# A change to a kernel

A Trainium2 kernel in Tile. Each change is traced through the code before it is run; then its result is given, and at the end why.

## The inputs

From the reference program:

~~~python
kernel_name = 'mk_xattn_seq_d1_seqx_r4_c0a098'
~~~

The reference program's inputs, by name, type and shape:

~~~text
x: float32 [2, 1024, 256]
ctx_768: float32 [2, 154, 192]
L0_xattn_ln1_g: float32 [256]
L0_xattn_ln1_b: float32 [256]
L0_xattn_ln2_g: float32 [256]
L0_xattn_ln2_b: float32 [256]
L0_xattn_ln3_g: float32 [256]
L0_xattn_ln3_b: float32 [256]
L0_xattn_sa_wq: float32 [256, 1024]
L0_xattn_sa_wk: float32 [256, 1024]
L0_xattn_sa_wv: float32 [256, 1024]
L0_xattn_sa_wo: float32 [1024, 256]
L0_xattn_sa_bo: float32 [256]
L0_xattn_ca_wq: float32 [256, 1024]
L0_xattn_ca_wk: float32 [192, 1024]
L0_xattn_ca_wv: float32 [192, 1024]
L0_xattn_ca_wo: float32 [1024, 256]
L0_xattn_ca_bo: float32 [256]
L0_xattn_ff_w1: float32 [256, 2048]
L0_xattn_ff_b1: float32 [2048]
L0_xattn_ff_w2: float32 [1024, 256]
L0_xattn_ff_b2: float32 [256]
~~~

## The kernel

This version passes the check below.

~~~python
from contextlib import ExitStack
import concourse.bass as bass
import concourse.tile as tile
from concourse import mybir
from concourse.masks import make_identity
from concourse._compat import with_exitstack
F32 = mybir.dt.float32
AF = mybir.ActivationFunctionType
ALU = mybir.AluOpType
AX = mybir.AxisListType
P = 128
EPS = 1e-5
@with_exitstack
def tile_transformer_block(ctx: ExitStack, tc: tile.TileContext, a: dict, out: bass.AP):
    nc = tc.nc
    x, cond = a["x"], a["ctx_768"]
    w = {k[len("L0_xattn_"):]: v for k, v in a.items() if k.startswith("L0_xattn_")}
    B, S, D = x.shape
    T, DC = cond.shape[1:]
    DA = w["sa_wq"].shape[1]
    DF = w["ff_w2"].shape[0]
    DH = 64
    NPAIR = DA // (2 * DH)
    HP = NPAIR // 2
    NT = S // P
    GT = 4
    NG = NT // GT
    NC = D // P
    HR = P // 2
    NH = D // HR
    CC = DC // 2
    KP = T // 2
    KB = 32
    NB = -(-T // KB)
    VC = 2 * P
    HB = 512
    QG = 2 * KB
    TP = NB * KB
    NM = P // QG
    QH = S // 2
    GH = QH // QG
    NK = HB // KB
    TG = HB // T
    NF = DF // P
    SH = GH // 2
    TF = 2
    LAG = SH // 2
    scale = DH ** -0.5
    const = ctx.enter_context(tc.tile_pool(name="const", bufs=1))
    one = ctx.enter_context(tc.tile_pool(name="one", bufs=1))
    wpool = ctx.enter_context(tc.tile_pool(name="w", bufs=1))
    p2 = ctx.enter_context(tc.tile_pool(name="p2", bufs=2))
    small = ctx.enter_context(tc.tile_pool(name="small", bufs=4))
    pt_ = ctx.enter_context(tc.tile_pool(name="pt", bufs=2))
    pp_ = ctx.enter_context(tc.tile_pool(name="pp", bufs=6))
    ps_s = ctx.enter_context(tc.tile_pool(name="ps_s", bufs=2, space=bass.MemoryType.PSUM))
    ps_m = ctx.enter_context(tc.tile_pool(name="ps_m", bufs=2, space=bass.MemoryType.PSUM))
    ps_o = ctx.enter_context(tc.tile_pool(name="ps_o", bufs=2, space=bass.MemoryType.PSUM))
    def mm_tile(name):
        return ps_m.tile([P, HB], F32, tag="mm", name=name)
    def sum_tile(name):
        return ps_o.tile([P, HB], F32, tag="po", name=name)
    xt = {
        (b, g): const.tile([P, GT, D], F32, tag=f"x{b}{g}", name=f"x{b}{g}")
        for b in range(B) for g in range(NG)
    }
    def load_x(queue, b, t):
        queue.dma_start(
            out=xt[b, t // GT][:, t % GT:t % GT + 2, :],
            in_=x[b, t * P:(t + 2) * P, :].rearrange("(t p) d -> p t d", p=P),
        )
    names = ["ln1_g", "ln1_b", "ln2_g", "ln2_b", "ln3_g", "ln3_b", "ff_b1"]
    twice = names[:4]
    n_of = {n: w[n].shape[0] // (HR if n in twice else P) for n in names}
    n_rows = sum(n_of.values())
    cols = const.tile([P, n_rows], F32, tag="cols", name="cols")
    row_of, r = {}, 0
    for n in names:
        k = n_of[n]
        row_of[n] = r
        if n.startswith("ln1"):
            n_cols = r + k
        r += k
    rows = pp_.tile([n_rows - n_cols, P], F32, tag="P", name="rows")
    for t in range(0, NT // 2, 2):
        load_x(nc.sync, 0, t)
        load_x(nc.scalar, 0, NT // 2 + t)
    for n in names[:2]:
        for r0 in range(0, P, HR):
            (nc.scalar if n == names[0] else nc.sync).dma_start(
                out=cols[r0:r0 + HR, row_of[n]:row_of[n] + NH],
                in_=w[n].rearrange("(r p) -> p r", p=HR),
            )
    bias = {}
    def load_bias(n):
        bias[n] = one.tile([P, D], F32, tag="bias", name=n)
        nc.sync.dma_start(out=bias[n], in_=w[n].partition_broadcast(P))
    def load_rows(pool, tag, name, src, p, queue=nc.sync):
        c = src.shape[0] // p
        t = pool.tile([p, c, src.shape[1]], F32, tag=tag, name=name)
        queue.dma_start(out=t, in_=src.rearrange("(c p) f -> p c f", p=p))
        return t
    def load_slice(name, c0, n, p):
        own = w[name][:, c0:c0 + n]
        if p != HR:
            return load_rows(wpool, name[3:], f"{name}_{c0}", own, p)
        t = wpool.tile(
            [P, NH, n], F32, tag=name[3:], name=f"{name}_{c0}", bufs=2 if name[3:] == "wq" else 1)
        for r0 in range(0, P, HR):
            nc.sync.dma_start(out=t[r0:r0 + HR], in_=own.rearrange("(c p) f -> p c f", p=HR))
        return t
    wsl, wo = {}, {}
    def load_weights(kind, pr, what):
        if kind == "sa" or what == "q" or what == "k":
            wsl[kind, pr, what] = load_slice(
                f"{kind}_w{what}", pr * P, P, HR if kind == "sa" or what == "q" else CC)
        elif pr % 2 == 0:
            wsl[kind, pr, what] = load_slice(f"{kind}_w{what}", pr * P, VC, CC)
    def load_out(kind):
        wo[kind] = load_rows(const, "wo", kind + "_wo", w[kind + "_wo"], P)
    def load_ahead_parts():
        wo["sa"] = const.tile([P, NPAIR, D], F32, tag="wo", name="sa_wo")
        def tile_of_x(t):
            nc.sync.dma_start(
                out=xt[B - 1, t // GT][:, t % GT, :], in_=x[B - 1, t * P:(t + 1) * P, :])
        def chunk(i):
            nc.sync.dma_start(out=wo["sa"][:, i, :], in_=w["sa_wo"][i * P:(i + 1) * P, :])
        pieces = ([lambda t=t: tile_of_x(t) for t in tile_order("sa")]
                  + [lambda i=i: chunk(i) for i in range(NPAIR)])
        slots = [u * 2 * SH + n for u in range(1, HP + 1) for n in (0, 1, 4, 5)]
        return dict(zip(slots, pieces))
    for what in "qkv":
        load_weights("sa", 0, what)
    for n in names[2:]:
        own = rows[row_of[n] - n_cols:row_of[n] - n_cols + n_of[n], :]
        p = HR if n in twice else P
        for f in range(0, P, p):
            nc.sync.dma_start(out=own[:, f:f + p], in_=w[n].rearrange("(r p) -> r p", p=p))
    cn = []
    for b in range(B):
        cn.append(pp_.tile([KP, 2, DC], F32, tag="P", name=f"cn{b}"))
        nc.sync.dma_start(out=cn[b], in_=cond[b].rearrange("(t p) d -> p t d", p=KP))
    load_bias("sa_bo")
    power = const.tile([P, 2], F32, tag="power", name="power")
    nc.gpsimd.memset(power, -0.5)
    ident = const.tile([P, P], F32, tag="ident", name="ident")
    make_identity(nc, ident)
    ctxT = const.tile([CC, 2, B * TP], F32, tag="ctxT", name="ctxT")
    nc.gpsimd.memset(ctxT, 0.0)
    def turn_rows():
        pt = spare["bank"]("p_rows")
        nc.tensor.transpose(
            pt[:, :n_rows - n_cols], rows, ident[:n_rows - n_cols, :n_rows - n_cols]
        )
        return lambda: nc.scalar.copy(cols[:, n_cols:], pt[:, :n_rows - n_cols])
    def turn_context(b):
        pc = spare["bank"](f"pc{b}")
        for c in range(2):
            for i in range(2):
                nc.tensor.transpose(
                    pc[:CC, c * T + i * KP:c * T + (i + 1) * KP],
                    cn[b][:, i, c * CC:(c + 1) * CC], ident[:KP, :KP],
                )
        return lambda: nc.scalar.copy(
            ctxT[:, :, b * TP:b * TP + T], pc[:CC, :2 * T].rearrange("p (c k) -> p c k", c=2)
        )
    hT, vs, qk, oT = {}, {}, {}, {}
    spare = {"bank": mm_tile, "out": mm_tile}
    added = set()
    def norm_pieces(kind, b, first=False):
        ln = {"sa": "ln1", "ca": "ln2", "ff": "ln3"}[kind]
        g0, b0 = row_of[ln + "_g"], row_of[ln + "_b"]
        st = {}
        nh = NC if kind == "ff" else NH
        order = tile_order(kind)
        def stats(t):
            if t == 0:
                st["hT"] = hT[kind, b] = p2.tile(
                    [P, nh, NC * S // nh], F32, tag="hT", name=f"hT_{ln}_{b}")
            if t % 2 == 0:
                st["mv", t] = small.tile([P, 2, 2], F32, tag="mv", name=f"mv_{ln}_{b}_{t}")
            s6 = small.tile([P, 6], F32, tag="st", name=f"st_{ln}_{b}_{t}")
            nc.vector.bn_stats(s6, xt[b, order[t] // GT][:, order[t] % GT, :])
            nc.vector.bn_aggr(st["mv", t // 2 * 2][:, t % 2, :], s6)
        def deviation(t):
            mv = st["mv", t]
            var = small.tile([P, 2], F32, tag="var", name=f"var_{ln}_{b}_{t}")
            (nc.vector if first else nc.gpsimd).tensor_scalar(
                var, mv[:, :, 1], EPS, 1.0, op0=ALU.add, op1=ALU.mult
            )
            rstd = small.tile([P, 2], F32, tag="rstd", name=f"rstd_{ln}_{b}_{t}")
            nc.gpsimd.tensor_tensor(rstd, var, power, ALU.pow)
            st["rstd", t] = rstd
        def normalize(t):
            rstd = st["rstd", t]
            off = small.tile([P, 2], F32, tag="off", name=f"off_{ln}_{b}_{t}")
            nc.vector.scalar_tensor_tensor(
                off, st["mv", t][:, :, 0], -1.0, rstd, op0=ALU.mult, op1=ALU.mult
            )
            pool, tag = (one, "xn") if narrow(kind, b) and not first else (pp_, "P")
            xn = pool.tile([P, nh, 2, D // nh], F32, tag=tag, name=f"xn_{ln}_{b}_{t}")
            st["xn", t] = xn
            for i in range(2):
                xs = xt[b, order[t + i] // GT][:, order[t + i] % GT, :]
                xs, own = xs.rearrange("p (c d) -> p c d", c=nh), xn[:, :, i, :]
                if kind == "ca" and not narrow(kind, b) or first and i == 1:
                    nc.gpsimd.tensor_scalar(
                        own, xs, rstd[:, i:i + 1], off[:, i:i + 1], op0=ALU.mult, op1=ALU.add)
                else:
                    nc.scalar.activation(
                        own, xs, AF.Identity, bias=off[:, i:i + 1], scale=rstd[:, i:i + 1])
        def turn(t):
            n = 2 if first else 1
            bank = mm_tile if first and t == 2 else spare["bank"]
            ph = [bank(f"ph_{ln}_{b}_{t}_{i}") for i in range(n)]
            for i in range(2 * D // P):
                nc.tensor.transpose(
                    ph[i * n * P // (2 * D)][:, i % (2 * D // P // n) * P:][:, :P],
                    st["xn", t].rearrange("p c i d -> p (c i d)")[:, i * P:(i + 1) * P], ident)
            def store():
                k = NC * 2 * P // nh
                for c in range(nh):
                    own = st["hT"][:, c, t // 2 * k:(t // 2 + 1) * k]
                    turned = ph[c * n // nh][:, c % (nh // n) * k:][:, :k]
                    gain, shift = cols[:, g0 + c:g0 + c + 1], cols[:, b0 + c:b0 + c + 1]
                    if first and c < nh // 2:
                        nc.vector.tensor_scalar(
                            own, turned, gain, shift, op0=ALU.mult, op1=ALU.add
                        )
                    else:
                        nc.scalar.activation(own, turned, AF.Identity, bias=shift, scale=gain)
            return store
        return (
            [lambda t=t: stats(t) for t in range(NT)],
            *([lambda t=t, f=f: f(t) for t in range(0, NT, 2)] for f in (deviation, normalize, turn)),
        )
    def tile_order(kind):
        if kind == "ff":
            return list(range(NT))
        return [t for i in range(NT // 2) for t in (i, NT // 2 + i)]
    def narrow(kind, b):
        return kind == "sa" or kind == "ca" and b < B - 1
    def add_biases(kind, b):
        bo = {"sa": "sa_bo", "ca": "ca_bo", "ff": "ff_b2"}[kind]
        def add(t):
            xs = xt[b, t // GT][:, t % GT, :]
            nc.gpsimd.tensor_tensor(xs, xs, bias[bo], ALU.add)
        later.extend(lambda t=t: add(t) for t in range(NT))
        if b == B - 1 and kind != "ff":
            later.append(lambda: load_bias({"sa": "ca_bo", "ca": "ff_b2"}[kind]))
    def norm_beside(kind, b):
        after = {"sa": None, "ca": "sa", "ff": "ca"}[kind]
        stats, deviation, normalize, turn = norm_pieces(kind, b)
        n = 1 if narrow(kind, b) else 2
        lag = {}
        for fns, first in ((turn, 3), (stats, 0), (deviation, 1), (normalize, 2)):
            for i, fn in enumerate(fns):
                t = i if fns is stats else 2 * i + 1
                lag.setdefault(first + t // n, []).append((fn, fns is turn))
        for k in range(NT // n + 3):
            tiles = tile_order(kind)[k * n:(k + 1) * n]
            needs = [(after, b, half, t) for half in range(2) for t in tiles if after]
            def step(fns=lag[k]):
                done = [fn() for fn, _ in fns]
                return next((fn for fn in done if fn), None)
            side.append((any(turns for _, turns in lag[k]), needs, step))
        if not narrow(kind, b):
            side.append((False, (), lambda: add_biases(kind, b)))
    def two_banks(name):
        return [mm_tile(f"{name}_{r}") for r in range(2)]
    def project_both(pq, wt, h, m, t0=0, n=S // 2, at=0):
        for c in range(NH):
            for f in range(0, P, m):
                for r in range(2):
                    own = slice(r * HR, (r + 1) * HR)
                    nc.tensor.matmul(
                        pq[r][f:f + m, at:at + n], lhsT=wt[own, c, f:f + m],
                        rhs=h[own, c, t0:t0 + n], start=(c == 0), stop=(c == NH - 1),
                        tile_position=(r * HR, f),
                    )
    def take_both(dst, pq, mul=None, t0=0, n=S // 2, shared=False):
        for r in range(2):
            k0, own = r * S // 2 + t0, pq[r][:, :n]
            if mul is not None:
                if shared and r:
                    nc.vector.tensor_scalar(
                        dst[:, k0:k0 + n], own, mul, 1.0, op0=ALU.mult, op1=ALU.mult)
                else:
                    nc.scalar.activation(dst[:, k0:k0 + n], own, AF.Copy, scale=mul)
                continue
            dk = dst.rearrange("p (h n j) -> p n h j", h=2, j=KB)[:, k0 // QG:(k0 + n) // QG]
            own = own.rearrange("p (n h j) -> p n h j", h=2, j=KB)
            if shared and r:
                nc.vector.tensor_copy(dk, own)
            else:
                nc.scalar.copy(dk, own)
    def project_self_values(v, pv, wt, h, i0, n, soon):
        for i in range(i0, i0 + n):
            for c in range(NH):
                for r in range(2):
                    own = slice(r * HR, (r + 1) * HR)
                    nc.tensor.matmul(
                        pv[r][:, i * P:(i + 1) * P], lhsT=h[own, c, i * P:(i + 1) * P],
                        rhs=wt[own, c, :], start=(c == 0), stop=(c == NH - 1),
                        tile_position=(r * HR, 0),
                    )
        def store():
            tiles = [slice(r * GT + i0, r * GT + i0 + n) for r in range(2)]
            for r in range(2):
                nc.scalar.copy(
                    v[:, tiles[r], 0, :],
                    pv[r][:, i0 * P:(i0 + n) * P].rearrange("p (t d) -> p t d", d=P))
            if i0 + n == GT:
                move()
        def other_half():
            nc.sync.dma_start(out=v[:QG, :, 1, :], in_=v[QG:, :, 0, :])
            nc.sync.dma_start(out=v[QG:, :, 1, :], in_=v[:QG, :, 0, :])
        def move():
            if soon:
                other_half()
            else:
                later.append(other_half)
        return store
    def costing(n, fn):
        fn.banks = n
        return fn
    def self_unit(b, pr):
        qk["sa", b, pr] = (
            p2.tile([P, S], F32, tag="QT", name=f"q_sa{b}_{pr}"),
            p2.tile([P, S], F32, tag="KT", name=f"k_sa{b}_{pr}"),
            pt_.tile([P, NT, 2, P], F32, tag="V", name=f"v_sa{b}_{pr}"),
        )
    def self_queries(b, pr, m=KB, t0=0):
        pq = two_banks(f"pq_sa{b}_{pr}")
        project_both(pq, wsl["sa", pr, "q"], hT["sa", b], m, t0, S // 2 - t0)
        return lambda: take_both(qk["sa", b, pr][0], pq, scale, t0, S // 2 - t0)
    def self_pieces(b, pr, parts=1):
        def q():
            self_unit(b, pr)
            return self_queries(b, pr)
        def k():
            pk = two_banks(f"pk_sa{b}_{pr}")
            project_both(pk, wsl["sa", pr, "k"], hT["sa", b], KB)
            return lambda: take_both(qk["sa", b, pr][1], pk)
        return [costing(2, q), costing(2, k)] + value_pieces(b, pr, parts)
    def value_pieces(b, pr, parts, soon=True):
        n = GT // parts
        return [
            costing(2, lambda i=i: project_self_values(
                qk["sa", b, pr][2], two_banks(f"pv_sa{b}_{pr}_{i}"), wsl["sa", pr, "v"],
                hT["sa", b], i * n, n, soon))
            for i in range(parts)
        ]
    def out_piece(kind, b, half, t):
        o = oT[kind, b, half]
        py = spare["out"](f"py_{kind}{b}_{half}_{t}")
        for i in range(HP):
            nc.tensor.matmul(
                py[:, :D], lhsT=o[:, i, t * P:(t + 1) * P], rhs=wo[kind][:, half * HP + i, :],
                start=(i == 0), stop=(i == HP - 1),
            )
        xs = xt[b, t // GT][:, t % GT, :]
        def add():
            nc.vector.tensor_tensor(xs, py[:, :D], xs, ALU.add)
            added.add((kind, b, half, t))
        add.adds = True
        return add
    def scores(u, q, k, g):
        sc = ps_s.tile([P, 2, HB], F32, tag="s", name=f"s_{u}")
        for a4 in range(4):
            a2, h = divmod(a4, 2)
            for j in range(2):
                r = slice(j * DH, (j + 1) * DH)
                c = g * QG + a2 * KB
                nc.tensor.matmul(
                    sc[a4 * KB:(a4 + 1) * KB, j, :], lhsT=q[r, c:c + KB],
                    rhs=k[r, h * HB:(h + 1) * HB], start=True, stop=True,
                    tile_position=(j * DH, a4 * KB),
                )
        return sc
    def exponents(u, sc, st, i):
        pr = pp_.tile([P, 2, HB], F32, tag="P", name=f"p_{u}")
        for j in range(2):
            nc.scalar.activation(
                pr[:, j, :], sc[:, j, :], AF.Exp, bias=st[:, 0, 0, i, j:j + 1],
                accum_out=st[:, 0, 1, i, j:j + 1],
            )
        return pr
    def exchange(st):
        for a4 in range(4):
            o4 = a4 ^ 1
            nc.sync.dma_start(
                out=st[a4 * KB:(a4 + 1) * KB, 1], in_=st[o4 * KB:(o4 + 1) * KB, 0]
            )
    def join(u, st):
        dd = small.tile([P, 2, 4], F32, tag="dd", name=f"dd_{u}")
        neg = st[:, :, 0].rearrange("p s i j -> p s (i j)")
        nc.gpsimd.tensor_tensor(dd[:, 0, :], neg[:, 1, :], neg[:, 0, :], ALU.subtract)
        nc.gpsimd.tensor_tensor(dd[:, 1, :], neg[:, 0, :], neg[:, 1, :], ALU.subtract)
        nc.gpsimd.tensor_scalar(dd, dd, 0.0, 1.0, op0=ALU.min, op1=ALU.mult)
        ee = small.tile([P, 2, 4], F32, tag="ee", name=f"ee_{u}")
        nc.scalar.activation(ee, dd, AF.Exp)
        zz = small.tile([P, 2, 4], F32, tag="zz", name=f"zz_{u}")
        nc.gpsimd.tensor_tensor(zz, ee, st[:, :, 1].rearrange("p s i j -> p s (i j)"), ALU.mult)
        den = small.tile([P, 4], F32, tag="den", name=f"den_{u}")
        nc.gpsimd.tensor_tensor(den, zz[:, 0, :], zz[:, 1, :], ALU.add)
        return ee, den
    def weigh(po, v, pT, t):
        for e in range(2):
            for a2 in range(2):
                r = slice(a2 * QG, (a2 + 1) * QG)
                n = 2 * t + (e ^ a2)
                for j in range(2):
                    nc.tensor.matmul(
                        po[a2][j * DH:(j + 1) * DH, :QH // 2],
                        lhsT=v[r, t, e, j * DH:(j + 1) * DH], rhs=pT[r, j * NK + n, :],
                        start=(t == 0 and e == 0), stop=(t == NT - 1 and e == 1),
                        tile_position=(a2 * QG, j * DH),
                    )
    work, outs = [], []
    side, lates = [], []
    drain = []
    stores, adds = [], []
    later = []
    def run(piece):
        done = piece()
        if done is not None:
            (adds if getattr(done, "adds", False) else stores).append(done)
    def flush(queue):
        for fn in queue:
            fn()
        queue.clear()
    def run_work(n, n_side, bank=None, n_sum=0):
        while n > 0 and work:
            n -= work[0].banks
            run(work.pop(0))
        for _ in range(min(n_side, len(side))):
            needs_bank, needs, fn = side[0]
            if needs_bank and not bank and n <= 0 or not added.issuperset(needs):
                break
            if needs_bank and not bank:
                n -= 1
            spare["bank"] = bank or mm_tile
            run(fn)
            side.pop(0)
        for i in range(min(max(n, 0) + n_sum, len(outs))):
            spare["out"] = mm_tile if i < n else sum_tile
            run(outs.pop(0))
    def out_pieces(kind, b, half, tiles):
        outs.extend(lambda t=t: out_piece(kind, b, half, t) for t in tiles)
    units = [(b, pr) for b in range(B) for pr in range(NPAIR)]
    NU = len(units)
    SA = 2 * SH * NU
    joins, groups, halves = [], [], {}
    def scale_groups(u, st, members):
        ee, den = join(u, st)
        def reciprocals():
            rd = small.tile([P, 4], F32, tag="rd", name=f"rd_{u}")
            nc.vector.reciprocal(rd, den)
            for i, pr in enumerate(members):
                for j in range(2):
                    c = 2 * i + j
                    nc.gpsimd.tensor_scalar(
                        pr[:, j, :], pr[:, j, :], rd[:, c:c + 1], ee[:, 0, c:c + 1],
                        op0=ALU.mult, op1=ALU.mult,
                    )
                groups.append(pr)
        return reciprocals
    def turn_groups(p):
        h, g = divmod(p, SH)
        if g == 0:
            halves[h] = pt_.tile([P, 2 * NK, QH // 2], F32, tag="pT", name=f"pT_{h}")
        for i in range(2):
            c = (2 * g + i) * KB
            nc.vector.transpose(
                halves[h][:, :, c:c + KB], groups.pop(0).rearrange("p j (n k) -> p (j n) k", k=KB)
            )
    def self_values(h, part):
        b, pr = units[h // 2]
        if part == 0:
            bank = sum_tile if h < 2 * NU - 1 else mm_tile
            halves[h, "po"] = [bank(f"po_{h}_{a2}") for a2 in range(2)]
            if pr % HP == 0 and h % 2 == 0:
                oT["sa", b, pr // HP] = pt_.tile([P, HP, S], F32, tag="oT", name=f"o_sa{b}_{pr}")
        po = halves[h, "po"]
        for t in range(NT // 2 * part, NT // 2 * (part + 1)):
            weigh(po, qk["sa", b, pr][2], halves[h], t)
        if part == 0:
            return None
        dst = oT["sa", b, pr // HP][:, pr % HP, (h % 2) * QH:(h % 2 + 1) * QH]
        def store():
            for a2 in range(2):
                nc.scalar.copy(
                    dst.rearrange("p (g a i) -> p g a i", a=2, i=KB)[:, :, a2, :],
                    po[a2][:, :QH // 2].rearrange("p (g i) -> p g i", i=KB),
                )
        return store
    def self_first(p):
        b, pr = units[p // (2 * SH)]
        g = p % (2 * SH)
        q, k, _ = qk["sa", b, pr]
        st = small.tile([P, 2, 2, 2, 2], F32, tag="st8", name=f"st_{p}")
        sc = [scores(f"{p}_{i}", q, k, 2 * g + i) for i in range(2)]
        for i in range(2):
            nc.vector.tensor_reduce(st[:, 0, 0, i, :], sc[i], AX.X, ALU.max, negate=True)
        def then():
            members = [exponents(f"{p}_{i}", sc[i], st, i) for i in range(2)]
            late = scale_groups(*joins.pop(0)) if joins else None
            exchange(st)
            joins.append((p, st, members))
            return late
        return then
    held = []
    def self_beside(ui):
        parts = 2 if 0 < ui < HP else 1
        nxt = self_pieces(*units[ui + 1], parts) if ui + 1 < NU else cross_pieces(*units[0])
        if ui + 1 < NU:
            work.extend(nxt)
        else:
            work.extend(nxt[:1])
            held.extend(nxt[1:])
        if ui >= HP:
            ob, oh = divmod((ui - HP) // HP, 2)
            t0 = (ui % HP) * 2
            out_pieces("sa", ob, oh, tile_order("ca")[t0:t0 + 2])
        if ui == 1:
            norm_beside("sa", 1)
        if ui in (HP, HP + 2):
            add_biases("sa", (ui - HP) // 2)
        if ui == NPAIR + 1:
            norm_beside("ca", 0)
    def load_ahead(p):
        ui, n = divmod(p, 2 * SH)
        for what in "qkv":
            at = {"q": 2, "k": 3, "v": 2 * SH - 1}[what] + 3 * (ui == 0 and what != "v")
            if n != at:
                continue
            if ui + 2 < NU:
                load_weights("sa", units[ui + 2][1], what)
            elif ui + 2 == NU or what == "q":
                load_weights("ca", units[ui + 2 - NU][1], what)
        if p in (SA - 3, SA - 2):
            load_weights("ca", units[p - SA + 4][1], "kq"[p - SA + 3])
    CG = [(t, min(TG, NT - t)) for t in range(0, NT, TG)]
    CA = len(CG) * NU
    crossed, pTc = {}, {}
    def cross_queries(b, pr, m=P, bank=mm_tile):
        q = qk["ca", b, pr, "q"] = p2.tile([P, S], F32, tag="QT", name=f"q_ca{b}_{pr}")
        pq = [bank(f"pq_ca{b}_{pr}_{r}") for r in range(2)]
        project_both(pq, wsl["ca", pr, "q"], hT["ca", b], m)
        return lambda: take_both(q, pq, scale)
    def cross_keys(b, pr, bank=mm_tile):
        k = qk["ca", b, pr, "k"] = p2.tile([P, S], F32, tag="KT", name=f"k_ca{b}_{pr}")
        pk = bank(f"pk_ca{b}_{pr}")
        for c in range(2):
            nc.tensor.matmul(
                pk[:, :T], lhsT=wsl["ca", pr, "k"][:, c, :],
                rhs=ctxT[:, c, b * TP:b * TP + T], start=(c == 0), stop=(c == 1),
            )
        return lambda: nc.scalar.copy(k[:, :T], pk[:, :T])
    def context_values(b, pr):
        v = vs["ca", b, pr // 2] = pt_.tile([P, NM + 2, VC], F32, tag="V", name=f"v_ca{b}_{pr}")
        nc.vector.memset(v[:, NM:, :], 0.0)
        pv = mm_tile(f"pv_ca{b}_{pr}")
        for n, k0 in enumerate((0, TP - P)):
            for c in range(2):
                nc.tensor.matmul(
                    pv[:, n * VC:(n + 1) * VC], lhsT=ctxT[:, c, b * TP + k0:b * TP + k0 + P],
                    rhs=wsl["ca", pr, "v"][:, c, :], start=(c == 0), stop=(c == 1),
                )
        last = P // KB - 1
        def store():
            for n in range(NM):
                own = slice(n * QG, (n + 1) * QG)
                nc.scalar.copy(v[own, n, :], pv[own, :VC])
            nc.scalar.copy(v[last * KB:, NM + last % 2, :], pv[last * KB:, VC:])
            later.insert(0, lambda: [
                nc.sync.dma_start(
                    out=v[(1 - n) * QG:(2 - n) * QG, n, :], in_=v[n * QG:(n + 1) * QG, n, :])
                for n in range(NM)
            ])
            later.insert(1, lambda: [
                nc.sync.dma_start(
                    out=v[a4 * KB:(a4 + 1) * KB, NM + a4 % 2, :],
                    in_=v[last * KB:, NM + last % 2, :])
                for a4 in range(last)
            ])
        return store
    def cross_pieces(b, pr):
        return [costing(2, lambda: cross_queries(b, pr, KB)), costing(1, lambda: cross_keys(b, pr)),
                costing(1, lambda: context_values(b, pr))]
    def cross_first(c):
        ui, n = divmod(c, len(CG))
        b, pr = units[ui]
        t0, nt = CG[n]
        q, k = qk["ca", b, pr, "q"], qk["ca", b, pr, "k"][:, :T]
        sc = ps_s.tile([P, 2, HB], F32, tag="s", name=f"sc_{c}")
        for i in range(nt):
            for j in range(2):
                r = slice(j * DH, (j + 1) * DH)
                nc.tensor.matmul(
                    sc[:, j, i * T:(i + 1) * T], lhsT=q[r, (t0 + i) * P:(t0 + i + 1) * P],
                    rhs=k[r, :], start=True, stop=True,
                )
        neg = small.tile([P, 2, 4], F32, tag="zz", name=f"neg_{c}")
        nc.vector.tensor_reduce(
            neg[:, :, :nt], sc[:, :, :nt * T].rearrange("p j (i k) -> p j i k", k=T), AX.X, ALU.max,
            negate=True,
        )
        def then():
            pr_ = pp_.tile([P, 2, TG, NB * KB], F32, tag="P", name=f"p_{c}")
            nc.gpsimd.memset(pr_[:, :, :, T:], 0.0)
            den = small.tile([P, 2, TG], F32, tag="den", name=f"den_{c}")
            for j in range(2):
                for i in range(nt):
                    nc.scalar.activation(
                        pr_[:, j, i, :T], sc[:, j, i * T:(i + 1) * T], AF.Exp,
                        bias=neg[:, j, i:i + 1], accum_out=den[:, j, i:i + 1],
                    )
            def late():
                rden = small.tile([P, 2, TG], F32, tag="rden", name=f"rden_{c}")
                nc.vector.reciprocal(rden[:, :, :nt], den[:, :, :nt])
                for j in range(2):
                    for i in range(nt):
                        nc.gpsimd.tensor_scalar(
                            pr_[:, j, i, :T], pr_[:, j, i, :T], rden[:, j, i:i + 1], 1.0,
                            op0=ALU.mult, op1=ALU.mult,
                        )
                crossed[c] = pr_
            return late
        return then
    def cross_turn(c):
        ui, n = divmod(c, len(CG))
        t0, nt = CG[n]
        pr_ = crossed.pop(c)
        for j in range(2):
            nc.vector.transpose(
                pTc["ring"][:, ui % 3, :, j, t0 * KB:(t0 + nt) * KB].rearrange(
                    "p n (i q) -> p i n q", q=KB),
                pr_[:, j, :nt, :].rearrange("p i (n k) -> p i n k", k=KB),
            )
    def cross_regroup(c):
        ui, n = divmod(c - len(CG) - 2, len(CG))
        if n != 0 or not 0 <= ui < NU:
            return
        for a2 in range(2):
            for a4 in range(P // KB):
                half, e = divmod(a4, 2)
                own = slice(a4 * KB, (a4 + 1) * KB)
                src = slice((2 * half + a2) * KB, (2 * half + a2 + 1) * KB)
                blocks = pTc["ring"][src, ui % 3, :2 * NM].rearrange("p (m e) j q -> p m e (j q)", e=2)
                nc.sync.dma_start(
                    out=pTc["pairs"][own, a2].rearrange("p m j q -> p m (j q)"), in_=blocks[:, :, e])
    def cross_values(ui, a2):
        b, pr = units[ui]
        v, v0 = vs["ca", b, pr // 2], pr % 2 * P
        if a2 == 0 and pr % HP == 0:
            oT["ca", b, pr // HP] = pt_.tile([P, HP, S], F32, tag="oT", name=f"o_ca{b}_{pr}")
        quarters = (a2, 2 + a2)
        po = {a4: (mm_tile if a2 else sum_tile)(f"poc_{ui}_{a4}") for a4 in quarters}
        for m in range(NM + 1):
            for a4 in quarters:
                r0 = a4 // 2 * QG
                r = slice(r0, r0 + QG)
                for j in range(2):
                    nc.tensor.matmul(
                        po[a4][j * DH:(j + 1) * DH, :NT * KB],
                        lhsT=v[r, m + a2 * (m == NM), v0 + j * DH:v0 + (j + 1) * DH],
                        rhs=pTc["pairs"][r, a2, m, j] if m < NM else
                        pTc["ring"][r, ui % 3, NB - 1, j, :],
                        start=(m == 0), stop=(m == NM),
                        tile_position=(r0, j * DH),
                    )
        dst = oT["ca", b, pr // HP][:, pr % HP, :].rearrange(
            "p (t a q) -> p t a q", a=P // KB, q=KB)
        def store():
            for a4 in quarters:
                nc.vector.tensor_copy(
                    dst[:, :, a4, :], po[a4][:, :NT * KB].rearrange("p (t q) -> p t q", q=KB)
                )
        return store
    def cross_beside(ui):
        if ui == 2:
            norm_beside("ca", B - 1)
        if ui > HP + 1:
            ob, oh = divmod((ui - HP - 2) // HP, 2)
            t0 = ((ui - HP - 2) % HP) * 2
            out_pieces("ca", ob, oh, (t0, t0 + 1))
        if ui == NU - 4:
            norm_beside("ff", 0)
    def cross_drain(c):
        n = c - 2
        if 0 <= n < CA:
            cross_turn(n)
    def cross_weigh(c):
        ui, n = divmod(c - 2 * len(CG) - 1, len(CG))
        if n == 0 and 0 <= ui < NU:
            for part in range(2):
                run(lambda: cross_values(ui, part))
            flush(stores)
    NBL = NT // TF
    FF = B * NBL * NF
    gated, sums = [], {}
    def hold_gated():
        wf = pt_.tile([P, 2 * NK, QH // 2], F32, tag="pT", name="wf").rearrange("p a b -> p (a b)")
        n1, n2 = NC * 2 * DF, NF * D
        w1 = wf[:, :n1].rearrange("p (c f) -> p c f", c=NC)
        w2 = wf[:, n1:n1 + n2].rearrange("p (f d) -> p f d", f=NF)
        pTc["pairs"] = wf[:, n1 + n2:n1 + n2 + 2 * NM * 2 * NT * KB].rearrange(
            "p (a m j q) -> p a m j q", a=2, m=NM, j=2)
        def part1(c, f):
            nc.sync.dma_start(out=w1[:, c, f:f + HB], in_=w["ff_w1"][c * P:(c + 1) * P, f:f + HB])
        def part2(f):
            nc.sync.dma_start(
                out=w2[:, f:f + 2, :],
                in_=w["ff_w2"][f * P:(f + 2) * P, :].rearrange("(f p) d -> p f d", p=P),
            )
        parts = [lambda c=c, f=f: part1(c, f) for c in range(NC) for f in range(0, 2 * DF, HB)]
        parts.extend(lambda f=f: part2(f) for f in range(0, NF, 2))
        return w1, w2, parts
    def gate_slot(k):
        blk, f = divmod(k, NF)
        b, t0 = divmod(blk * TF, NT)
        b1 = row_of["ff_b1"]
        h = hT["ff", b]
        if f == 0:
            sums[blk, "u"] = pt_.tile([P, NF, TF * P], F32, tag="V", name=f"u{blk}")
        pa = ps_s.tile([P, 2, HB], F32, tag="s", name=f"pa{k}")
        for half in (1, 0):
            for c in range(NC):
                nc.tensor.matmul(
                    pa[:, half, :TF * P],
                    lhsT=w1[:, c, half * DF + f * P:half * DF + (f + 1) * P],
                    rhs=h[:, c, t0 * P:(t0 + TF) * P], start=(c == 0), stop=(c == NC - 1),
                )
        gate = pp_.tile([P, TF * P], F32, tag="P", name=f"gate{k}")
        nc.scalar.activation(
            gate, pa[:, 1, :TF * P], AF.Gelu, bias=cols[:, b1 + NF + f:b1 + NF + f + 1]
        )
        nc.vector.scalar_tensor_tensor(
            sums[blk, "u"][:, f, :], pa[:, 0, :TF * P], cols[:, b1 + f:b1 + f + 1], gate,
            op0=ALU.add, op1=ALU.mult,
        )
        gated.append(k)
    def sum_slot():
        k = gated.pop(0)
        blk, f = divmod(k, NF)
        b, t0 = divmod(blk * TF, NT)
        if f == 0:
            sums[blk] = [sum_tile(f"pf{blk}_{i}") for i in range(TF)]
        for i in range(TF):
            nc.tensor.matmul(
                sums[blk][i][:, :D], lhsT=sums[blk, "u"][:, f, i * P:(i + 1) * P], rhs=w2[:, f, :],
                start=(f == 0), stop=(f == NF - 1),
            )
        if f < NF - 1:
            return None
        def store():
            n = TF if blk < B * NBL - 1 else 1
            for i in range(0, TF, n):
                for t in range(t0 + i, t0 + i + n):
                    xs = xt[b, t // GT][:, t % GT, :]
                    nc.vector.tensor_tensor(xs, sums[blk][t - t0][:, :D], xs, ALU.add)
                t = t0 + i
                (nc.scalar if i else nc.sync).dma_start(
                    out=out[b, t * P:(t + n) * P, :].rearrange("(t p) d -> p t d", p=P),
                    in_=xt[b, t // GT][:, t % GT:t % GT + n, :],
                )
        return store
    with tc.manual_schedule():
        stats, deviation, normalize, turn = norm_pieces("sa", 0, True)
        spare["bank"] = sum_tile
        def emit(*pieces):
            for piece in pieces:
                run(piece)
            flush(stores)
        self_unit(*units[0])
        own = [ps_s.tile([P, 2, HB], F32, tag="s", name=f"first_{r}") for r in range(2)]
        banks = {"q": [own[r][:, 0, :] for r in range(2)], "k": [own[r][:, 1, :] for r in range(2)]}
        def part(what, i):
            at = banks[what] if i < 2 else banks["k2"]
            project_both(at, wsl["sa", 0, what], hT["sa", 0], P, i * P, P, i % 2 * P)
        def take(what, i):
            at = banks[what] if i < 2 else banks["k2"]
            take_both(qk["sa", 0, 0]["qk".index(what)], at, scale if what == "q" else None,
                      i * P, 2 * P, shared=True)
        for _ in range(27):
            nc.tensor.transpose(own[0][:, 1, :P], ident, ident)
        emit(stats[0], stats[1], deviation[0])
        emit(stats[2], stats[3], normalize[0], deviation[1], stats[4], normalize[1])
        copies = [turn[0](), turn[1]()]
        copies[0]()
        part("q", 0)
        part("k", 0)
        emit(stats[5], deviation[2])
        copies[1]()
        emit(stats[6], normalize[2], stats[7], deviation[3])
        copies = turn[2]()
        part("q", 1)
        emit(normalize[3])
        copies()
        part("k", 1)
        copies = turn[3]()
        banks["k2"] = two_banks("first_k")
        part("k", 2)
        copies()
        take("q", 0)
        take("k", 0)
        part("k", 3)
        take("k", 2)
        ahead = load_ahead_parts()
        ahead[0] = lambda: load_weights("sa", units[1][1], "k")
        ahead[1] = lambda: load_weights("sa", units[1][1], "q")
        side.append((True, (), turn_rows))
        side.extend((True, (), lambda b=b: turn_context(b)) for b in range(B))
        work.append(costing(2, lambda: self_queries(*units[0], P, 2 * P)))
        work.extend(value_pieces(*units[0], 2, False))
        for p in range(SA):
            if p % (2 * SH) == 0:
                self_beside(p // (2 * SH))
            if p == SA - SH:
                work.extend(held)
                held.clear()
            then = self_first(p)
            flush(stores)
            late = then()
            if p >= LAG:
                turn_groups(p - LAG)
            flush(adds)
            if late:
                late()
            if later and (p < 2 * SH * HP or p % (2 * SH) in (2, 4, 6)):
                later.pop(0)()
            if p in ahead:
                ahead[p]()
            load_ahead(p)
            h, hg = divmod(p, SH)
            if h == 0 or hg < LAG:
                run_work(2 if p < SA - SH else 1, h % 2 or h == 0, sum_tile)
                if p == LAG:
                    load_weights("sa", units[1][1], "v")
            else:
                run(lambda: self_values(h - 1, hg - LAG))
        for c in range(CA):
            if c == 0:
                pTc["ring"] = pt_.tile(
                    [P, 2 * NK, QH // 2], F32, tag="pT", name="pT_ca"
                ).rearrange("p a b -> p (a b)")[:, :3 * 2 * NB * NT * KB].rearrange(
                    "p (u n j q) -> p u n j q", u=3, n=NB, j=2)
            if c == SH + 1:
                out_pieces("sa", B - 1, 1, tile_order("ca"))
                outs.append(lambda: load_out("ca"))
            if c == SH + 1:
                w1, w2, parts = hold_gated()
                add_biases("ca", 0)
                others = later[:] + [lambda: None] * (len(parts) - len(later))
                later[:] = [fn for pair in zip(parts, others) for fn in pair] + others[len(parts):]
            ui, n = divmod(c, len(CG))
            nxt = units[ui + 1] if ui + 1 < NU else None
            if n == 0:
                cross_beside(ui)
            elif n == 1 and 1 <= ui < NU - 2:
                load_weights("ca", units[ui + 2][1], "q")
            elif n == 2:
                for i, what in ((2, "k"), (1, "v")):
                    if 1 < ui + i < NU:
                        load_weights("ca", units[ui + i][1], what)
            if c == 0:
                run(lambda: cross_keys(*nxt))
            flush(adds)
            then = cross_first(c)
            flush(stores)
            if c == 1:
                turn_groups(SA - 2)
            if n == 1 and ui > 1 and nxt:
                run(lambda: cross_keys(*nxt, sum_tile))
                flush(stores)
            flush(drain)
            flush(lates)
            lates.append(then())
            if c == 0:
                drain.append(scale_groups(*joins.pop(0)))
            if c == 2:
                turn_groups(SA - 1)
            cross_drain(c)
            if c == 1:
                run(lambda: cross_queries(*nxt))
            elif c == 2:
                run(lambda: cross_queries(*units[2], bank=sum_tile))
            elif c == 3:
                run(lambda: self_values(2 * NU - 1, 0))
            elif c == 4:
                run(lambda: self_values(2 * NU - 1, 1))
                run(lambda: cross_keys(*nxt, sum_tile))
            elif n == 0 and ui:
                if nxt:
                    run(lambda: cross_queries(*nxt))
                run_work(0, 1, sum_tile)
            elif n == 1:
                run_work(0, 1, n_sum=1)
                if ui % 2 == 0:
                    run(lambda: context_values(*units[ui]))
                run_work(1, 0)
                flush(adds)
                flush(stores)
                cross_weigh(c)
            elif n == 2:
                run_work(0, 1, sum_tile)
                if len(outs) > 2:
                    run_work(2, 0)
            cross_regroup(c)
            for _ in range(min(2, len(later))):
                later.pop(0)()
        for k in range(FF):
            c = CA + k
            flush(adds)
            gate_slot(k)
            flush(stores)
            flush(lates)
            if k == 3 * len(CG) - 1:
                norm_beside("ff", B - 1)
            cross_drain(c)
            cross_weigh(c)
            cross_regroup(c)
            if k == 0:
                out_pieces("ca", B - 1, 0, range(NT - 2 * TF, NT))
            if k == len(CG) + 1:
                out_pieces("ca", B - 1, 1, range(NT))
            if k > len(CG) + 1:
                for _ in range(min(2, len(gated) - 1)):
                    run(sum_slot)
                flush(stores)
            run_work(2, 1)
            if later:
                later.pop(0)()
        while gated:
            run(sum_slot)
            flush(stores)
_INS = [
    "x", "ctx_768",
    "L0_xattn_ln1_g", "L0_xattn_ln1_b", "L0_xattn_ln2_g", "L0_xattn_ln2_b",
    "L0_xattn_ln3_g", "L0_xattn_ln3_b",
    "L0_xattn_sa_wq", "L0_xattn_sa_wk", "L0_xattn_sa_wv", "L0_xattn_sa_wo", "L0_xattn_sa_bo",
    "L0_xattn_ca_wq", "L0_xattn_ca_wk", "L0_xattn_ca_wv", "L0_xattn_ca_wo", "L0_xattn_ca_bo",
    "L0_xattn_ff_w1", "L0_xattn_ff_b1", "L0_xattn_ff_w2", "L0_xattn_ff_b2",
]
def kernel(**inputs):
    import numpy as _np
    import concourse.bacc as _bacc
    from concourse.bass_utils import run_bass_kernel_spmd as _run
    nc = _bacc.Bacc("TRN2", target_bir_lowering=False, num_devices=1)
    arrays, args = {}, {}
    for name in _INS:
        v = _np.ascontiguousarray(inputs[name])
        arrays[f"in_{name}_dram"] = v
        args[name] = nc.dram_tensor(
            f"in_{name}_dram", v.shape, mybir.dt.from_np(v.dtype), kind="ExternalInput"
        ).ap()
    shape = arrays["in_x_dram"].shape
    out = nc.dram_tensor("out_0_dram", shape, F32, kind="ExternalOutput").ap()
    with tile.TileContext(nc) as tc:
        tile_transformer_block(tc, args, out)
    r = _run(nc, [arrays], core_ids=[0])
    return r.results[0]["out_0_dram"]
~~~

## The check

Each version is built for the chip and then run in the instruction-level simulator with its race detector on. The run must end, and the outputs must be finite and agree with the reference within bounds. A version can fail by a data race, a semaphore race, a deadlock, NaN or inf, wrong values, a read of memory that it has not written, or a refusal by the build. The simulator fills memory that was never written with NaN and refuses most reads of bytes that still belong to an earlier tile. Tile gives a tile its slot at its first write; tiles of one tag take their slots in the order in which the code first writes them, while other ready work may be reordered; a deadlock over slots is found when the kernel is built.

## Change 1, to the kernel above

~~~diff
--- before.py
+++ after.py
@@ -165,7 +165,7 @@
             ctxT[:, :, b * TP:b * TP + T], pc[:CC, :2 * T].rearrange("p (c k) -> p c k", c=2)
         )
     hT, vs, qk, oT = {}, {}, {}, {}
-    spare = {"bank": mm_tile, "out": mm_tile}
+    spare = {"bank": mm_tile, "out": mm_tile, "turned": False}
     added = set()
     def norm_pieces(kind, b, first=False):
         ln = {"sa": "ln1", "ca": "ln2", "ff": "ln3"}[kind]
@@ -203,7 +203,7 @@
             for i in range(2):
                 xs = xt[b, order[t + i] // GT][:, order[t + i] % GT, :]
                 xs, own = xs.rearrange("p (c d) -> p c d", c=nh), xn[:, :, i, :]
-                if kind == "ca" and not narrow(kind, b) or first and i == 1:
+                if not narrow(kind, b) or first and i == 1:
                     nc.gpsimd.tensor_scalar(
                         own, xs, rstd[:, i:i + 1], off[:, i:i + 1], op0=ALU.mult, op1=ALU.add)
                 else:
@@ -223,7 +223,7 @@
                     own = st["hT"][:, c, t // 2 * k:(t // 2 + 1) * k]
                     turned = ph[c * n // nh][:, c % (nh // n) * k:][:, :k]
                     gain, shift = cols[:, g0 + c:g0 + c + 1], cols[:, b0 + c:b0 + c + 1]
-                    if first and c < nh // 2:
+                    if spare["turned"] or first and c < nh // 2:
                         nc.vector.tensor_scalar(
                             own, turned, gain, shift, op0=ALU.mult, op1=ALU.add
                         )
@@ -869,12 +869,12 @@
                 run(lambda: cross_keys(*nxt))
             flush(adds)
             then = cross_first(c)
+            if n == 1 and ui > 1 and nxt:
+                run(lambda: cross_keys(*nxt, sum_tile))
+                stores.insert(0, stores.pop())
             flush(stores)
             if c == 1:
                 turn_groups(SA - 2)
-            if n == 1 and ui > 1 and nxt:
-                run(lambda: cross_keys(*nxt, sum_tile))
-                flush(stores)
             flush(drain)
             flush(lates)
             lates.append(then())
@@ -895,9 +895,12 @@
             elif n == 0 and ui:
                 if nxt:
                     run(lambda: cross_queries(*nxt))
+                run_work(0, 1)
+            elif n == 1:
+                spare["turned"] = True
                 run_work(0, 1, sum_tile)
-            elif n == 1:
-                run_work(0, 1, n_sum=1)
+                flush(stores)
+                run_work(0, 0, n_sum=1)
                 if ui % 2 == 0:
                     run(lambda: context_values(*units[ui]))
                 run_work(1, 0)
@@ -905,29 +908,33 @@
                 flush(stores)
                 cross_weigh(c)
             elif n == 2:
-                run_work(0, 1, sum_tile)
+                run_work(0, 1, sum_tile if ui == HP - 1 else None)
                 if len(outs) > 2:
                     run_work(2, 0)
             cross_regroup(c)
             for _ in range(min(2, len(later))):
                 later.pop(0)()
+        spare["turned"] = False
         for k in range(FF):
             c = CA + k
             flush(adds)
             gate_slot(k)
             flush(stores)
             flush(lates)
-            if k == 3 * len(CG) - 1:
+            if k == 3 * len(CG):
                 norm_beside("ff", B - 1)
+            if k == 0:
+                out_pieces("ca", B - 1, 0, range(NT - 2 * TF, NT))
+            if k == 1:
+                run_work(2, 0)
+                flush(adds)
             cross_drain(c)
             cross_weigh(c)
             cross_regroup(c)
-            if k == 0:
-                out_pieces("ca", B - 1, 0, range(NT - 2 * TF, NT))
-            if k == len(CG) + 1:
+            if k == len(CG) + 2:
                 out_pieces("ca", B - 1, 1, range(NT))
             if k > len(CG) + 1:
-                for _ in range(min(2, len(gated) - 1)):
+                for _ in range(min(2, len(gated) - (1 if k < FF - 2 else 2))):
                     run(sum_slot)
                 flush(stores)
             run_work(2, 1)
~~~

### Trace

1. The diff, hunk by hunk.
- `spare` gains the key `"turned"`, initially False.
- `normalize`: the GpSimd `tensor_scalar` path now covers every non-narrow norm, so `ff` joins `ca` of b=1. It touches tag `P`, `rstd`, `off`.
- `turn`'s `store` uses VectorE when `spare["turned"]` is True. It reads one PSUM bank and `cols`, and writes `hT`.
- `cross_keys(*nxt, sum_tile)` at n==1 moves ahead of `flush(stores)`, and its store goes first (tag `po`, `KT`).
- n==0: side work loses its bank. n==1: side work gets a `sum_tile`, with a flush, then one out piece in `po`. n==2: a bank only if `ui == HP - 1`.
- Feed-forward loop: `turned` is reset, `norm_beside("ff", 1)` moves to k=9, out pieces of half 0 move earlier in k=0, `run_work(2, 0)` and `flush(adds)` are added at k=1, half 1 moves to k=5, and two gated entries are kept back at k≥62.

2. Sizes. `k[r, h * HB:...]` with h in 0..1 gives S=1024, so NT=8. One bank holding 2D columns gives D=256, so NC=2 and NH=4. Two tiles per unit over HP units cover NT, so HP=4, NPAIR=8, NU=16. SH=4, LAG=2. The ring uses NB=5 (2·NM+1), so TG=3, `CG` has length 3 and CA=48. The 8192-element `wf` gives DF=1024, NF=8, FF=64. PSUM is 4 banks of `s`, 2 of `mm`, 2 of `po`.

3. Are the new operands legal? GpSimd reads `xs` and writes `xn`, both SBUF, with `[P,1]` fp32 scalars. For `ff`, nh=2, so both sides are [P,2,128]. The VectorE store has a single PSUM tensor input; `gain` and `shift` are SBUF pointer scalars of one dtype. The Trainium skill's PSUM page limits VectorE to one PSUM tensor input, which holds here. The arithmetic is turned·gain+shift, the same as Identity with scale and bias. Values are kept.

4. Does `stores.insert(0, stores.pop())` take the right closure? `run` appends the keys store to `stores`, because it has no `adds` attribute, so pop returns it. Pending beside it is only the query store of the n=0 slot, which owns two `mm` banks. The n=0 slot no longer makes a `po` tile, since `run_work(0, 1)` breaks at `needs_bank and not bank and n <= 0`. Thus `po` holds one live tile when keys are computed. `KT` has two slots: unit ui still in use, ui+1 being written, and ui-1 last read at its n=2. This closes.

5. Does `ca` b=1 finish `hT` before its first reader, `cross_queries(units[8])` at c=21? Out pieces of `sa` b=1 half 1 arrive at c=5, in order 0,4,1,5,2,6,3,7, then `load_out`. c=5 runs 0,4.
- c=6: `norm_beside` queues seven steps plus the bias step; step 0 needs 0,4, which were added at this slot's `flush(adds)`. It runs.
- c=7: step 1 needs 1,5 and is refused; then out 1 goes in `po`, out 5 in `mm`, added.
- c=8: step 1 runs (no bank needed); outs 2,6.
- c=9: step 2. c=10: step 3 needs 3,7 and is refused; outs 3,7 run.
- c=11: ui=3=HP-1, so step 3 runs with a sum bank; its store is flushed at c=12.
- c=13, 16, 19: steps 4, 5, 6, each flushed in its slot.
The last turn is stored at c=19, ahead of c=21. `load_out` runs at c=13, before the first `ca` out piece at c=19.

6. Bank counts at an n==1 slot, c=19. Keys in `po` are stored by `flush(stores)`. Turn 3 takes a `po` and the new flush releases it. The out piece takes a `po`; `context_values(units[6])` takes an `mm`; `run_work(1, 0)` takes another `mm`. `flush(adds)` and `flush(stores)` precede `cross_weigh`, which takes two `po` and two `mm` and flushes. No third live tile of either tag occurs.

7. Bias timing for `ca` b=1: the non-bank step runs at c=20, after the last normalize at c=16. Its eight adds and `load_bias("ff_b2")` go through `later` in order, two per slot, so they finish near c=24, before any `ff` add uses `bias["ff_b2"]`.

8. `ff` b=0 is queued at c=36. Half 1 of `ca` b=0 adds tiles 0,1 at c=31, 2,3 at 34, 4,5 at 37, 6,7 at 40. Step 0 runs at c=36, step 1 at 37, step 2 at 38. Step 3 lacks a bank at 39, lacks tiles 6,7 at 40, lacks a bank at 41 and 42, and runs at 43; step 4 runs at 46. Does the xn of step 2 starve tag `P`? After it come p39 to p43, then turn 0, then the next xn as the sixth successor. `lag` is filled with `turn` first, so the old xn's last read is issued before the new write. Even strict rotation over six slots works.

9. First gate: `gate_slot(0)` at k=0 reads columns 0..255 of `hT["ff", 0]`, stored at c=43. Block 1 at k=8 uses the turn of c=46. Step 5 runs at k=0 (stored k=1), step 6 at k=1 (stored k=2), needed at k=16 and k=24. `hT` ff0 takes the slot of ca0, last read at c=18.

10. The k=1 addition. At k=0: one `mm` for the turn, one for out 4. At k=1 both are flushed before `run_work(2, 0)`, which makes outs 5,6 in `mm`; `flush(adds)` frees them before `cross_weigh(49)` (unit 14) takes two. Then turn 3 and out 7 take two again. At k=4 unit 15 finds nothing pending. Without that flush there would be a slot cycle; the printed line supplies it.

11. Half 1 outs at k=5 read `oT` completed at k=4; two per slot end at k=8, added at the top of k=9. The norm queued at k=9 finishes its turns at k=15, before block 4 at k=32. Biases of `ff` b=0 run from k=2 to k=9; tiles 0,1 are done before the output store at k=8.

12. Could a pair of sum slots straddle two blocks with the store pending? k=5 to k=8 pop 0..7 in pairs, ending on f=7; afterwards one per slot. k=62 pops none, k=63 pops 61, and the final loop pops 62 and 63 with a flush each. No straddle, none lost. `u` tiles reuse slots long since read: u1 at k=8 follows unit 15's weigh at k=4.

13. Weighing. No fault was found. The riskiest access is the read of `hT["ca", 1]` at c=21, made tight by removing banks at n=0 and n=2; it is covered by the n==1 `run_work(0, 1, sum_tile)` and `flush(stores)` at c=19. The next risk is the `mm` count at k=1, closed by `flush(adds)`. The forecast is a pass.

Verdict before the run: it passes the check (chance of passing: 90 in 100).

### Result

The version passed the check. It also gave the right result on a Trainium2 chip.

## Why change 1 passed

A near version deadlocked:

~~~text
DeadlockException: Deadlock detected!
Tile poc_14_1_13885 (needed by I-13887, InstMatmult from kernel.py::666) is waiting for a slot of tag 'mm' of pool 'ps_m' (bufs=2); all of that tag's slots are held by py_ca1_0_5_13859, py_ca1_0_6_13864.
If the tiles on a line above must be live at the same time, raise bufs= for their tag or give some of them another tag.
  line 967, in kernel: with tile.TileContext(nc) as tc:
~~~

From that version to this one:

~~~diff
--- before.py
+++ after.py
@@ -928,4 +928,5 @@
             if k == 1:
                 run_work(2, 0)
+                flush(adds)
             cross_drain(c)
             cross_weigh(c)
~~~

The tightest place is the second feed-forward slot, k=1. The change puts `run_work(2, 0)` ahead of `cross_weigh(c)`. At k=0 one of the four queued half-0 pieces, tile 4, runs beside a turn. At k=1 tiles 5 and 6 therefore take both `mm` slots, and their adds wait in `adds`. Then `cross_weigh(49)` runs unit (49−7)/3 = 14, whose second part takes two `mm` tiles for its quarters. It flushes only `stores`.

In this version `flush(adds)` comes first. Both VectorE adds read and release their banks before `poc_14_1` is first written.

The near version lacks exactly that line. Its message names `poc_14_1` waiting on `mm`, with both slots held by `py_ca1_0_5` and `py_ca1_0_6`. The adds that would free them come only at the next `flush(adds)`, after the weigh in the written order. The written order binds each engine here because these loops run inside `tc.manual_schedule()`, so VectorE cannot take the adds ahead of the weigh's copies. The build found the cycle, so no near program reached a chip.

The kernel before the change had no out pieces between the top-of-slot flush and the weigh at k=1. The other moves hold too: `hT["ca", 1]` gets its last turn at c=19 and is first read at c=21, and each `po` turn is flushed before the out piece.

The trace in hindsight. Step 10 decided it: it counted outs 5 and 6 in `mm`, placed unit 14 at c=49, and said that without the flush "there would be a slot cycle", which is what the near version's message shows. Recounted and holding: the side steps at c=6, 8, 9, 11, 13, 16 and 19, the `ff` steps at c=36, 37, 38, 43 and 46, and the sum pops 0 to 7 over k=5 to 8. Step 2 infers the shapes from loops and tile sizes; the message's b=1 with unit 14 agrees. The pass settles the doubts of steps 5, 8 and 11 about order and slots for the simulator; the chip run adds a right result there.

To carry over. When matmul work whose PSUM tiles are released by deferred adds is moved ahead of a consumer of the same tag, count the tag's live tiles at that consumer and check that the queue holding those adds is flushed first, not only the queue for other stores.
